# A change to a kernel

A Trainium2 kernel in raw Bass. Each change is traced through the code before it is run; then its result is given, and at the end why.

## The inputs

The reference program's inputs, by name, type and shape:

~~~text
x: float32 [32, 112, 256]
ctx_1024: float32 [32, 375, 256]
mask_BxS2_bk1: bool [32, 375]
L0_attn_q_a: float32 [16, 256, 64]
L0_attn_q_b: float32 [16, 64, 16]
L0_attn_k_a: float32 [16, 256, 64]
L0_attn_k_b: float32 [16, 64, 16]
L0_attn_v_w: float32 [256, 256]
L0_attn_v_b: float32 [256]
L0_attn_o_w: float32 [256, 256]
L0_attn_o_b: float32 [256]
L0_xattn_Wq: float32 [256, 512]
L0_xattn_Wkv: float32 [256, 1024]
L0_xattn_Wo: float32 [512, 256]
L0_xattn_ln_x_g: float32 [256]
L0_xattn_ln_x_b: float32 [256]
L0_xattn_ln_l_g: float32 [256]
L0_xattn_ln_l_b: float32 [256]
L0_xattn_ln_o_g: float32 [256]
L0_xattn_ln_o_b: float32 [256]
L0_ffn_router_w: float32 [256, 8]
L0_ffn_router_b: float32 [8]
L0_ffn_W1: float32 [8, 256, 128]
L0_ffn_b1: float32 [8, 128]
L0_ffn_W2: float32 [8, 128, 256]
L0_ffn_b2: float32 [8, 256]
L1_attn_W_DQ: float32 [256, 64]
L1_attn_W_UQ: float32 [64, 256]
L1_attn_W_QR: float32 [64, 128]
L1_attn_W_DKV: float32 [256, 64]
L1_attn_W_UK: float32 [64, 256]
L1_attn_W_UV: float32 [64, 256]
L1_attn_W_KR: float32 [256, 8]
L1_attn_W_O: float32 [256, 256]
L1_xattn_Wq: float32 [256, 256]
L1_xattn_Wk: float32 [256, 256]
L1_xattn_Wv: float32 [256, 256]
L1_xattn_Wo: float32 [256, 256]
L1_xattn_bo: float32 [256]
L1_ffn_wq: float32 [256, 256]
L1_ffn_wk: float32 [256, 256]
L1_ffn_wv: float32 [256, 256]
L1_ffn_wp: float32 [256, 256]
L1_ffn_wo: float32 [256, 256]
L1_ffn_ln1_g: float32 [256]
L1_ffn_ln1_b: float32 [256]
L1_ffn_ln2_g: float32 [256]
L1_ffn_ln2_b: float32 [256]
L1_ffn_sel_w: float32 [256, 32]
L1_ffn_keys: float32 [32, 256, 128]
L1_ffn_values: float32 [32, 128, 256]
~~~

## The kernel

This version passes the check below. Parts that the changes do not touch are left out, as marked.

~~~python
from contextlib import ExitStack
import numpy as np
import concourse.bass as bass
from concourse import mybir
F32 = mybir.dt.float32
U8 = mybir.dt.uint8
ACT = mybir.ActivationFunctionType
ALU = mybir.AluOpType
AX_X = mybir.AxisListType.X
P = 128
T = 112
D = 256
# ... lines 13 to 15 left out
SLOT = 32
# ... lines 17 to 22 left out
XH, XD = 8, 64
# ... lines 24 to 38 left out
CAUSAL_W = CONST["keep1T"][0]
# ... lines 40 to 47 left out
for _name, _width in (("earlier", T), ("upto", E1), ("slot0", E1), ("reply", 4 * K1), ("step", TOKENS // P), ("tile", PADDED), ("limit", TILES)):
# ... lines 49 to 51 left out
E0, K0 = 8, 2
# ... lines 53 to 118 left out
    def __init__(self, eng, sem, once=None):
        self.eng, self.sem, self.once = eng, sem, once
# ... lines 121 to 136 left out
    def link(self, ins):
        self.eng.wait_ge(self.sem, self.inc(ins))
# ... lines 139 to 142 left out
def over(eng, n, body, chain=None):
# ... lines 144 to 160 left out
def at_least(eng, sem, n):
    if not isinstance(n, int) or n > 0:
        eng.wait_ge(sem, n)
# ... lines 164 to 185 left out
def decoder(nc, t):
    NB = t["x"].shape[0]
    whole = ExitStack()
    with whole:
        def allocators(stack, tag):
            def sb(name, shape, dt=F32):
                return stack.enter_context(nc.sbuf_tensor(f"{tag}_{name}", shape, dt))
            def psum(name, shape=(P, 512)):
                return stack.enter_context(nc.psum_tensor(f"{tag}_{name}", list(shape), F32))
# ... lines 195 to 200 left out
            def sem(name):
                sems.append(nc.alloc_semaphore(f"{tag}_{name}"))
                return sems[-1]
            return sb, psum, sem
        sb, _, _ = allocators(whole, "g")
        X = sb("residual", [P, NB, D])
        C = sb("constants", [P, CONST_W])
        half = sb("minus_half", [P, 4])
        def const(name, parts=P):
            at, width = CONST[name]
            return C[0:parts, at:at + width]
        G = dict(NB=NB, X=X, constants=C, const=const, half=half, alloc=allocators, t=t)
        with ExitStack() as layer1:
# ... lines 214 to 220 left out
            W1, ahead = layer1_weights(nc, G, layer1)
            with ExitStack() as ffn:
                M = first_weights(nc, G, ffn, W1)
# ... lines 224 to 238 left out
def load_layer0(nc, G, stack, background):
    t, NB = G["t"], G["NB"]
    sb, _, sem = G["alloc"](stack, "w0")
# ... lines 242 to 260 left out
    with ExitStack() as own:
        sbt, psum, sem = G["alloc"](own, "p0")
        low = {n: (sbt(f"{n}a", [P, H // 2, D]), sbt(f"{n}b", [P, H // 2, 2 * HD])) for n in ("q", "k")}
        bank = [psum(f"bank{i}") for i in range(4)]
# ... lines 265 to 278 left out
        def _(act):
# ... lines 280 to 284 left out
            loads = [(G["constants"][:, 0:CAUSAL_W], t["constants"][:, 0:CAUSAL_W]),
# ... lines 286 to 335 left out
def frames(eng, NB, body, chain=None, ahead=AHEAD, behind=BEHIND, turns=2, unroll=None):
# ... lines 337 to 354 left out
def attention(nc, G, stack, cfg):
    NB, const = G["NB"], G["const"]
    plan = cfg.plan
    U = plan.units
    sb, psum, sem = G["alloc"](stack, cfg.tag)
# ... lines 360 to 404 left out
        chain = Chain(pool, pool_chain)
# ... lines 406 to 440 left out
    def _(act):
        cfg.act_start(act)
        def body(e, par):
            for s in range(U):
# ... lines 445 to 450 left out
                if unit(e, s, cfg.exp_lag):
# ... lines 452 to 458 left out
                    for h in range(nh):
                        cols = slice(h * wk, (h + 1) * wk)
                        ins = nc.scalar.activation(probs[u % 2][0:T, cols], src[0:T, cols], ACT.Exp, scale=cfg.scale,
                                                   bias=minus_top[0:T, u % 2, h:h + 1],
# ... lines 463 to 474 left out
        chain = Chain(dve, dve_chain, once=dve_once)
# ... lines 476 to 512 left out
        self.grouped, self.until, self.NB = grouped, until, NB
# ... lines 514 to 525 left out
def stream(nc, G, stack, cfg):
    NB, plan = G["NB"], cfg.plan
    sb, psum, sem = G["alloc"](stack, cfg.tag)
# ... lines 529 to 532 left out
    cfg.psum = psum
# ... lines 534 to 568 left out
        chain = Chain(dve, dve_chain, once=dve_once)
# ... lines 570 to 584 left out
        self.X, self.const = G["X"], G["const"]
        self.NB = G["NB"]
# ... lines 587 to 596 left out
    def allocate_norm(self, sb, sem, tag=""):
# ... lines 598 to 605 left out
        self.nc.gpsimd.tensor_tensor(n.rstd[0:T, :], n.var[0:T, :], self.G["half"][0:T, 0:1],
                                     ALU.pow).then_inc(n.rstd_ready, 1)
# ... lines 608 to 612 left out
        bank = ring.claim(pe, c, e)
# ... lines 614 to 674 left out
        bank = self.ring.claim(pe, c, body)
# ... lines 676 to 681 left out
        bank = self.ring.claim(pe, c, body)
# ... lines 683 to 690 left out
        bank = self.ring.claim(pe, c, body)
# ... lines 692 to 696 left out
        bank = self.ring.take(act, c, body)
        self.ring.freed(self.nc.scalar.activation(dst, src_of(bank), ACT.Copy), c)
class FirstDispatch:
    Q, SENT, ROOMS = 4, 28, 2
    GROUPED = ("gnorm", "gpow", "gscale", "gT0", "gT1", "route", "choose1", "rank", "choose2", "choose3")
    UNTIL = dict.fromkeys(("tag", "gcopy", "gs0", "gs1"), SENT)
    PE = ("gT0", "gT1", "route", "rank")
    ACT = ("gT0", "gT1", "route", "gcopy")
    DVE = ("gstats", "gnorm", "gscale", "route", "choose1", "choose2", "choose3", "tag")
    POOL = ("gpow", "gs0", "gs1")
    def __init__(self, nc, G, stack, M, W, W1):
        self.nc, self.G, self.M = nc, G, M
        sb, _, _ = G["alloc"](stack, "d0")
        Q, E, K, NB = self.Q, E0, K0, G["NB"]
# ... lines 711 to 714 left out
        self.gates = flat["rv"][:, 0:NB * E].rearrange("p (b e) -> p b e", e=E)
# ... lines 716 to 755 left out
    def room(self, b):
        return self.rows[0:T, K0 * (b % self.ROOMS):K0 * (b % self.ROOMS) + K0, :]
# ... lines 758 to 761 left out
            gp.tensor_tensor(self.rstd[0:T, :], self.var[0:T, :], self.G["half"][0:T, 0:self.Q], ALU.pow).then_inc(self.rstd_ready, 1)
# ... lines 763 to 775 left out
        nc, ring, phase, Q, E = self.nc, self.phase.ring, self.phase, self.Q, E0
        bank = ring.claim(pe, c, 0)
# ... lines 778 to 801 left out
        nc, phase, Q = self.nc, self.phase, self.Q
# ... lines 803 to 813 left out
    def dve(self, dve, name, b, c, chain):
        nc, ring, phase, Q, E, K = self.nc, self.phase.ring, self.phase, self.Q, E0, K0
        X, g = self.G["X"], b // Q
# ... lines 817 to 846 left out
        elif name == "choose1":
# ... lines 848 to 868 left out
            gates = self.gates[0:T, g * Q:(g + 1) * Q, :]
# ... lines 870 to 895 left out
class LatentAttention(Phase):
# ... lines 897 to 957 left out
            self.nc.gpsimd.tensor_tensor(self.crstd[0:CK, :], self.cvar[0:CK, :], self.G["half"][0:CK, 0:CC],
                                         ALU.pow).then_inc(self.crstd_ready, 1)
# ... lines 960 to 975 left out
    def pe(self, pe, name, b, par, c, body):
# ... lines 977 to 1016 left out
        elif name in ("s0", "s1", "s2", "s3"):
# ... lines 1018 to 1022 left out
            for i in range(2):
                half = slice(XD * i, XD * (i + 1))
# ... lines 1025 to 1036 left out
        elif name in ("heads0", "heads1"):
            bank = ring.claim(pe, c, body)
            half = int(name[5])
# ... lines 1040 to 1060 left out
    def act(self, act, name, b, par, c, body):
# ... lines 1062 to 1064 left out
        elif name in ("ctx0", "ctx1"):
            f = int(name[3])
            bank = ring.take(act, c, body)
            ring.freed(nc.scalar.activation(self.kv[:, f, 0:S2], bank[:, 0:S2], ACT.Identity,
                                            bias=W["lnx"][:, 1, f:f + 1], scale=W["lnx"][:, 0, f:f + 1]), c)
        elif name == "lat":
            bank = ring.take(act, c, body)
            for f in range(DC):
                ins = nc.scalar.activation(self.kv[:, f, S2:S2 + T], bank[:, f * T:(f + 1) * T], ACT.Identity,
                                           bias=W["lnl"][:, 1, f:f + 1], scale=W["lnl"][:, 0, f:f + 1])
            ring.freed(ins, c)
        elif name in ("q0", "q1"):
            half = slice(2 * int(name[1]), 2 * int(name[1]) + 2)
# ... lines 1078 to 1089 left out
        elif name in ("s0", "s1", "s2", "s3"):
            m = int(name[1])
            act.wait_ge(self.tops_ready, b * 4 + m + 1)
            for i in range(2):
                u = 2 * m + i
                nc.scalar.activation(self.probs[u % 6][0:T, :], self.held[m % 2][0:T, i, :], ACT.Exp, scale=self.scale,
                                     bias=self.minus_top[0:T, m % 2, i:i + 1],
# ... lines 1097 to 1101 left out
    def arrived(self, eng):
        eng.wait_ge(self.W["cross"]["loaded"], 16 * len(self.W["cross"]["loads"]))
# ... lines 1104 to 1112 left out
    def dve(self, dve, name, b, par, c, body, chain):
        nc, ring, X = self.nc, self.ring, self.X
# ... lines 1115 to 1117 left out
        elif name == "stats":
            self.norm_stats(self.norm, X[0:T, b, :], chain)
            dve.wait_ge(self.ctx_loaded[par], loads(b, par))
# ... lines 1121 to 1128 left out
        elif name in ("s0", "s1", "s2", "s3"):
            m = int(name[1])
            if m == 0:
                dve.wait_ge(self.mask_loaded[par], loads(b, par))
# ... lines 1133 to 1159 left out
        elif name in ("heads0", "heads1"):
            half = int(name[5])
# ... lines 1162 to 1183 left out
def load_context(W, G, sp, batches, before_reuse=None):
    def load(b, par, before=None):
# ... lines 1186 to 1189 left out
        sp.dma_start(W["mask"][par][0:T, :], G["t"]["mask"][b].partition_broadcast(T)).then_inc(W["mask_loaded"][par], 16)
# ... lines 1191 to 1200 left out
def loads(b, par):
# ... lines 1202 to 1211 left out
        bank = self.ring.claim(pe, c, body)
# ... lines 1213 to 1220 left out
        bank = self.ring.claim(pe, c, body)
# ... lines 1222 to 1227 left out
        bank = self.ring.claim(pe, c, body)
# ... lines 1229 to 1242 left out
        bank = self.ring.claim(pe, c, body)
# ... lines 1244 to 1249 left out
        bank = self.ring.claim(pe, c, body)
# ... lines 1251 to 1257 left out
        bank = self.ring.claim(pe, c, body)
# ... lines 1259 to 1271 left out
        bank = ring.take(dve, c, body)
# ... lines 1273 to 1278 left out
        bank = self.ring.take(dve, c, body)
        self.ring.freed(self.nc.vector.tensor_tensor(self.X[0:T, b, :], bank[0:T, 0:D], self.X[0:T, b, :], ALU.add), c)
class CausalAttention(Streamed):
# ... lines 1282 to 1303 left out
    def sync(self, sp):
# ... lines 1305 to 1315 left out
        sp.dma_start(slots[E0 * REGION:E0 * REGION + P, :], empty[:, :]).then_inc(self.G["emptied0"], 16)
    def soon_arrived(self, eng):
        eng.wait_ge(self.W["soon"]["loaded"], 16 * len(self.W["soon"]["loads"]))
# ... lines 1319 to 1356 left out
    def act(self, act, name, b, par, c, body):
# ... lines 1358 to 1381 left out
        elif name == "onT":
# ... lines 1383 to 1386 left out
            for f in range(DC):
                ins = nc.scalar.activation(self.normedT[:, f, :], bank[:, f * T:(f + 1) * T], ACT.Identity,
                                           bias=self.W["vb"][:, f:f + 1])
            ring.freed(ins, c)
    def dve(self, dve, name, b, par, c, body, chain):
        nc, ring, X = self.nc, self.ring, self.X
# ... lines 1393 to 1396 left out
        elif name == "scale":
            self.reuse(dve, "xT", b)
            self.norm_scale(dve, self.norm, b, self.xn[0:T, :], X[0:T, b, :]).then_inc(self.xn_ready, 1)
# ... lines 1400 to 1402 left out
        elif name == "bias":
            nc.vector.tensor_tensor(X[0:T, b, :], X[0:T, b, :], self.W["ob"][0:T, :], ALU.add).then_inc(self.x_biased, 1)
        elif name == "bound":
            dve.wait_ge(self.scored, b + 1)
            at_least(dve, self.exped, b)
            nc.vector.scalar_tensor_tensor(
                self.held[0:T, :, :].rearrange("t (j i) k -> t j (i k)", j=HS),
                self.scores[0:T, :].rearrange("t (j c) -> t j c", c=512)[:, :, 0:4 * T], -BIG,
                bc(self.const("keep0", T), 1, HS), ALU.max, ALU.min).then_inc(self.bounded, 1)
# ... lines 1412 to 1423 left out
class RotaryAttention(Streamed):
# ... lines 1425 to 1445 left out
    def sync(self, sp):
# ... lines 1447 to 1449 left out
        sp.wait_ge(late["loaded"], 16 * len(late["loads"]))
# ... lines 1451 to 1531 left out
    def dve(self, dve, name, b, par, c, body, chain):
        nc, ring, X, const = self.nc, self.ring, self.X, self.const
        if name == "stats":
            self.norm_stats(self.norm, X[0:T, b, :], chain)
        elif name == "scale":
            self.reuse(dve, "xT", b)
            self.norm_scale(dve, self.norm, b, self.xn[0:T, :], X[0:T, b, :]).then_inc(self.xn_ready, 1)
# ... lines 1539 to 1541 left out
        elif name == "bound":
            dve.wait_ge(self.scored, b + 1)
            at_least(dve, self.exped, b)
            nc.vector.scalar_tensor_tensor(self.clipped[0:T, :, :],
                                           self.scores[0:T, :].rearrange("t (a c) -> t a c", c=512)[:, :, 0:HG * T], -80.0,
                                           bc(const("keep1T", T), 1, HS), ALU.max, ALU.min).then_inc(self.clipped_ready, 1)
# ... lines 1548 to 1569 left out
class ContextAttention(Streamed):
# ... lines 1571 to 1602 left out
        NB, ctx = self.NB, self.G["t"]["ctx_1024"]
# ... lines 1604 to 1632 left out
    def set_up_tiles(self, pool):
        gp = self.nc.gpsimd
        for i in range(self.plan.turns):
            gp.tensor_copy(self.slots[i][:, :, 0:S2], bc(bc(self.const("row16"), 1, HG)[:, :, 0], 2, S2)).then_inc(self.set_up, 1)
# ... lines 1637 to 1651 left out
    def pe(self, pe, name, b, par, c, body):
        nc, ring, W = self.nc, self.ring, self.W
        slots = self.slots[par]
        if name in ("g0", "g1", "g2", "g3", "h0", "h1", "h2", "h3"):
            g, half = int(name[1]), "gh".index(name[0])
# ... lines 1657 to 1665 left out
            ins.then_inc(self.scored[half], 1)
# ... lines 1667 to 1777 left out
    def bank_free(self, pe, name, b):
# ... lines 1779 to 1782 left out
        else:
# ... lines 1784 to 1786 left out
            for half in range(2):
                pe.wait_ge(self.maxed[half], min(n, self.NB * HG) if isinstance(b, int) else n)
    def dve(self, dve, name, b, par, c, body, chain):
        nc, ring, X, const = self.nc, self.ring, self.X, self.const
        if name == "stats":
            self.norm_stats(self.norm, X[0:T, b, :], chain)
        elif name == "scale":
            self.reuse(dve, "xT", b)
            self.norm_scale(dve, self.norm, b, self.xn[0:T, :], X[0:T, b, :]).then_inc(self.xn_ready, 1)
            nc.vector.tensor_tensor(X[0:T, b, :], X[0:T, b, :], self.W["cb"][0:T, :], ALU.add).then_inc(self.x_biased, 1)
        elif name in ("g0", "g1", "g2", "g3", "h0", "h1", "h2", "h3"):
            g, half = int(name[1]), "gh".index(name[0])
            dve.wait_ge(self.scored[half], b * HG + g + 1)
            nc.vector.tensor_reduce(self.top[0:T, g, 2 * half:2 * half + 2],
                                    self.scores[0:T, 1024 * half:1024 * (half + 1)].rearrange("t (a c) -> t a c", c=512)[:, :, 0:S2],
                                    AX_X, ALU.max).then_inc(self.maxed[half], 1)
            if name == "h3":
                if isinstance(b, int) and b == 0:
                    dve.wait_ge(self.set_up, 3 * self.plan.turns + 1)
                for half in range(2):
                    dve.wait_ge(self.maxed[half], b * HG + HG)
# ... lines 1808 to 1835 left out
class Dispatch:
    Q, CHOSEN, SENT, ROOMS = 4, 28, 24, 3
    GROUPED = ("gnorm", "gpow", "gscale", "gT0", "gT1", "route", "choose1", "rank", "choose2", "choose3")
    UNTIL = {**dict.fromkeys(GROUPED + ("gstats",), CHOSEN), **dict.fromkeys(("tag", "gcopy", "gs0", "gs1", "gs2", "gs3"), SENT)}
    PE = ("gT0", "gT1", "route", "rank")
    ACT = ("gT0", "gT1", "route", "gcopy")
    DVE = ("gstats", "gnorm", "gscale", "choose1", "choose2", "choose3", "tag")
# ... lines 1843 to 1845 left out
        sb, _, _ = G["alloc"](layer1, "d2")
        Q, E, t = self.Q, E1, G["t"]
# ... lines 1848 to 1860 left out
        self.loads = [(self.flat["wp"][:, 0:TABLE_W - CONST_W], t["constants"][:, CONST_W:TABLE_W]),
                      (self.route[:], t["L1_ffn_sel_w"].rearrange("(c p) e -> p c e", p=P))]
# ... lines 1863 to 1867 left out
        Q = self.Q
# ... lines 1869 to 1879 left out
    def sync(self, sp):
        for dst, src in self.loads:
            sp.dma_start(dst, src).then_inc(self.loaded, 16)
        sp.wait_ge(self.loaded, 16 * len(self.loads))
    def arrived(self, eng):
        eng.wait_ge(self.loaded, 16 * len(self.loads))
# ... lines 1886 to 1894 left out
    def room(self, b):
        return self.rows[0:T, K1 * (b % self.ROOMS):K1 * (b % self.ROOMS) + K1, :]
    def pool(self, pool, name, b):
        gp = self.nc.gpsimd
        if name == "gpow":
            pool.wait_ge(self.var_ready, b // 4 + 1)
            gp.tensor_tensor(self.rstd[0:T, :], self.var[0:T, :], self.G["half"][0:T, 0:self.Q], ALU.pow).then_inc(self.rstd_ready, 1)
        else:
# ... lines 1903 to 1908 left out
            gp.indirect_dma_start(self.G["slots"][:, :], bass.IndirectOffsetOnAxis(self.slot_of[0:T, b, k:k + 1], 0),
                                  self.room(b)[:, k, :], None).then_inc(self.sent[b % self.ROOMS], 16)
# ... lines 1911 to 1914 left out
        nc, ring, phase, Q, E = self.nc, self.phase.ring, self.phase, self.Q, E1
        bank = ring.claim(pe, c, 0)
# ... lines 1917 to 1934 left out
            nc.tensor.matmul(bank[0:T, 0:Q * E], self.part("earlier", T), self.more[g % 2][0:T, :, :].rearrange("t q e -> t (q e)"),
                             start=True, stop=False)
# ... lines 1937 to 1939 left out
    def act(self, act, name, b, c):
        nc, ring, Q = self.nc, self.phase.ring, self.Q
# ... lines 1942 to 1954 left out
        elif name == "gcopy":
            self.landed(act, b)
            act.wait_ge(self.xn_ready, g + 1)
            nc.scalar.activation(self.room(b)[:, :, 0:D], bc(self.xn[b % 8][0:T, :], 1, K1), ACT.Copy).then_inc(self.copied, 1)
    def dve(self, dve, name, b, c, chain):
        nc, ring, phase, Q, E, K = self.nc, self.phase.ring, self.phase, self.Q, E1, K1
        S, g = self.G["S2"], b // Q
# ... lines 1962 to 2030 left out
class RelativeAttention(Streamed):
# ... lines 2032 to 2058 left out
        self.bias = [sb(f"bias{i}", [P, 2, 4, 2 * T]) for i in range(N)]
# ... lines 2060 to 2110 left out
            gp.tensor_tensor(self.rstd2[0:T, :], self.square[0:T, :], self.G["half"][0:T, 0:1],
                             ALU.pow).then_inc(self.rstd2_ready, 1)
# ... lines 2113 to 2153 left out
                    ins = nc.tensor.matmul(self.scores[0:T, at:at + RPW], self.q[par][rows, p, f, :], W["pT"][rows, f, :],
                                           start=True, stop=True)
# ... lines 2156 to 2168 left out
    def act(self, act, name, b, par, c, body):
        nc, ring = self.nc, self.ring
        if name == "xT":
            ln = self.W["rln"]
            bank = ring.take(act, c, body)
            for f in range(DC):
                ins = nc.scalar.activation(self.xT[par][:, f, :], bank[:, f * T:(f + 1) * T], ACT.Identity,
                                           bias=ln[:, 1, f:f + 1], scale=ln[:, 0, f:f + 1])
# ... lines 2177 to 2184 left out
        elif name in ("copy0", "copy1"):
# ... lines 2186 to 2188 left out
            nc.scalar.activation(self.by_position[0:T, f, :, :].rearrange("t (j p) r -> t j (p r)", p=2),
                                 self.scores[0:T, :].rearrange("t (j c) -> t j c", c=512)[:, :, 0:2 * RPW],
                                 ACT.Copy).then_inc(self.positioned[f], 1)
# ... lines 2192 to 2203 left out
    def dve(self, dve, name, b, par, c, body, chain):
        nc, ring, X, S = self.nc, self.ring, self.X, self.G["S2"]
        if name == "stats":
            self.norm_stats(self.norm, X[0:T, b, :], chain)
        elif name == "scale":
            chain.link(self.norm_scale(dve, self.norm, b, S[0:T, b, :], X[0:T, b, :]))
# ... lines 2210 to 2216 left out
        elif name == "q":
            bank = ring.take(dve, c, body)
            for p in range(2):
                ins = nc.vector.tensor_scalar(self.q[par][:, p, :, :].rearrange("p f t -> p (f t)"), bank[:, 0:DC * T],
                                              self.const("parity")[:, p:p + 1], None, ALU.mult)
            ring.freed(ins, c)
        elif name == "add":
# ... lines 2224 to 2227 left out
            nc.vector.tensor_tensor(self.biased[0:T, :, :].rearrange("t (j f p) k -> t j f (p k)", j=4, f=2),
                                    self.scores[0:T, :].rearrange("t (j c) -> t j c", c=512)[:, :, 0:4 * T].rearrange("t j (f k) -> t j f k", f=2),
                                    self.bias[par][0:T, :, :, :].rearrange("t f j k -> t j f k"), ALU.add).then_inc(self.added, 1)
# ... lines 2231 to 2244 left out
def layer1_weights(nc, G, stack):
    t = G["t"]
    sb, _, sem = G["alloc"](stack, "w1")
    W = dict(ac=sb("ac", [P, DC, P]), akr=sb("akr", [P, DC, P]), aq=sb("aq", [P, H * SLOT]),
             akc=sb("akc", [P, H * SLOT]), av=sb("av", [P, D]), ao=sb("ao", [P, DC, D]),
             cq=sb("cq", [P, DC, D]), ck=sb("ck", [P, DC, D]), cv=sb("cv", [P, DC, D]), co=sb("co", [P, DC, D]), cb=sb("cb", [P, D]),
             rq=sb("rq", [P, DC, D]), rk=sb("rk", [P, DC, D]), rv=sb("rv", [P, DC, D]), ro=sb("ro", [P, DC, D]),
             rln=sb("rln", [P, 2, DC]), pT=sb("pT", [P, DC, RPW]), wp=sb("wp", [P, DC, D]))
    R = 64
    rows = lambda name: t[name].rearrange("(c p) n -> p c n", p=P)
    loads = [(W["ac"][:, :, 0:R], rows("L1_attn_W_DQ")), (W["ac"][:, :, R:2 * R], rows("L1_attn_W_DKV")),
             (W["cv"][:], rows("x_vT")),
             (W["wp"][:], rows("L1_ffn_wp")), (W["ao"][:], rows("L1_attn_W_O"))] + columns(W["rln"], t["L1_ffn_ln1_g"], t["L1_ffn_ln1_b"])
    W["late"] = dict(loads=[(W[n][:], rows(f"L1_ffn_w{n[1]}")) for n in ("rq", "rk", "rv", "ro")], loaded=sem("late"))
    heads = lambda tile, a, b: tile[a:b, :].rearrange("p (h s) -> p h s", s=SLOT)
# ... lines 2260 to 2263 left out
    W["late"]["loads"].append((W["cb"][:], t["L1_xattn_bo"].partition_broadcast(P)))
    for name, source in (("cq", "x_qT"), ("ck", "x_kT")):
        for f in range(DC):
            for c in range(DC):
                for half in range(2):
                    at = c * P + 64 * half
                    src = t[source][f * P:(f + 1) * P, c * P:(c + 1) * P].rearrange("p (h i d) -> p h i d", i=2, d=8)
                    slots.append((W[name][:, f, at:at + 64].rearrange("p (h d) -> p h d", d=8), src[:, :, half, :]))
    for a in range(HS):
        slots.append((W["akr"][:, :, SLOT * a + HD:SLOT * a + HD + 8], rows("L1_attn_W_KR")))
    return W, dict(loads=loads + slots, zero=[W[n] for n in ("akr", "aq", "akc", "av")],
                   zeroed=sem("zeroed"), loaded=sem("loaded"))
def run_attention(nc, G, kind, W):
    with ExitStack() as stack:
        (stream if isinstance(kind, type) and issubclass(kind, (Streamed, LatentAttention)) else attention)(nc, G, stack, kind(nc, G, W))
# ... lines 2279 to 2290 stand in the diff
    return M
def columns(tile, gain, bias):
    return [(tile[:, i, c:c + 1], v.rearrange("(c p a) -> c p a", p=P, a=1)[c])
            for i, v in enumerate((gain, bias)) for c in range(DC)]
def first_experts(nc, G, M, W1, ahead):
    NB, X, const = G["NB"], G["X"], G["const"]
    E, K, Q, R, N = E0, K0, 4, 8, 6
    there = G["first"]
    LAST = NB // Q - 1
    assert there.SENT == LAST * Q
    slots, replies, spare = G["slots0"], G["replies0"], E * REGION
    weights, b2, part = M["weights"], M["b2"], there.part
    with ExitStack() as stack:
        sb, psum, sem = G["alloc"](stack, "m0")
        final = sb("final", [P, Q * K, D + 2])
        rows = sb("rows", [P, 2 * R, D + 2])
# ... lines 2307 to 2321 stand in the diff
        tile_turned, tile_ready, expert_ready = sem("tile_turned"), sem("tile_ready"), sem("expert_ready")
        hidden_full, hidden_ready, answered = sem("hidden_full"), sem("hidden_ready"), sem("answered")
        reply_ready, reply_listed = sem("reply_ready"), sem("reply_listed")
        gathered, added, positions = [sem(f"gathered{i}") for i in range(N)], sem("added"), sem("positions")
        chain_sem = sem("chain")
        block = stack.enter_context(nc.Block())
        @block.sync
        def _(sp):
# ... lines 2330 to 2343 left out
            for i in range(NB // 2):
                g = i % N
                at_least(sp, added, i - (N - 1))
                sp.dma_start(pairs[0:T, g, :, :],
# ... lines 2348 to 2353 stand in the diff
                for k in range(K):
                    pool.indirect_dma_start(slots[:, :], bass.IndirectOffsetOnAxis(there.slot_of[0:T, there.SENT + i, k:k + 1], 0),
                                            final[0:T, K * i + k, :], None).then_inc(sent, 16)
            for j in range(TILES0):
                pool.wait_ge(reply_ready, j + 1)
                pool.indirect_dma_start(replies[:, :], bass.IndirectOffsetOnAxis(reply_of[:, j:j + 1], 0),
                                        rows[:, R + j % R, 0:D], None).then_inc(replied[j % R], 16)
        @block.tensor
# ... lines 2362 to 2380 stand in the diff
            pe.wait_ge(tiled, 1)
            nc.tensor.matmul(bank[3][0:E, 0:1], part("upto0", E), tiles, start=True, stop=True).then_inc(ended, 1)
            gates_to_rows(2)
            bias(1)
            pe.wait_ge(listed, 1)
            nc.tensor.matmul(bank[2][0:1, 0:PADDED0], ones[0:E, 0:1], passed, start=True, stop=True).then_inc(placed, 1)
            nc.tensor.matmul(bank[3][0:1, 0:PADDED0], weight, passed, start=True, stop=True).then_inc(placed, 1)
            for g in range(2, NB // Q):
                if g + 1 < NB // Q:
                    gates_to_rows(g + 1)
                bias(g)
            def turn(j):
                pe.wait_ge(loaded[j % R], 16 * (j // R + 1))
                at_least(pe, tile_ready, j - 1)
                for f in range(DC):
                    ins = nc.tensor.transpose(bank[4 + j % 2][:, f * P:(f + 1) * P], rows[:, j % R, f * P:(f + 1) * P], const("ident"))
                ins.then_inc(tile_turned, 1)
# ... lines 2398 to 2404 left out
                ins.then_inc(hidden_full, 1)
            def down(j):
                pe.wait_ge(hidden_ready, j + 1)
# ... lines 2408 to 2417 stand in the diff
                    turn(j + 2)
                if j + 1 < TILES0:
                    up(j + 1)
                down(j)
            for later in (ahead, G["tables"]):
                pe.wait_ge(later["loaded"], 16 * len(later["loads"]))
            pos = const("pe").rearrange("p (f r) -> p f r", f=DC)
            for g in range(DC):
                for f in range(DC):
                    ins = nc.tensor.matmul(bank[2 + g][:, 0:RPW], W1["wp"][:, f, g * P:(g + 1) * P], pos[:, f, :],
                                           start=(f == 0), stop=(f == DC - 1))
                ins.then_inc(positions, 1)
        @block.scalar
# ... lines 2431 to 2438 stand in the diff
            for g in range(NB // Q):
                gates_rows(g)
            def hide(j):
                act.wait_ge(hidden_full, j + 1)
                at_least(act, answered, j - 1)
                nc.scalar.activation(hidden[j % 2][:, :], bank[6 + j % 2][:, 0:P], ACT.Gelu,
                                     bias=expert[j % 3][:, 2 * D:2 * D + 1]).then_inc(hidden_ready, 1)
            def reply(j):
# ... lines 2447 to 2449 left out
                nc.scalar.activation(rows[:, R + j % R, 0:D], bank[j % 2][:, 0:D], ACT.Copy,
# ... lines 2451 to 2454 left out
                    hide(j + 1)
                reply(j)
        @block.vector
# ... lines 2458 to 2472 stand in the diff
            chain.link(nc.vector.tensor_reduce(tiles, steps, AX_X, ALU.add))
            nc.vector.tensor_scalar(weight, tiles, -float(P), float(REGION), ALU.mult, ALU.add).then_inc(tiled, 1)
            add_bias(0)
            dve.wait_ge(ended, 1)
            chain.link(nc.vector.tensor_copy(ends, bank[3][0:E, 0:1]))
            nc.vector.tensor_scalar(passed, part("tile0", E), ends, None, ALU.is_ge).then_inc(listed, 1)
            add_bias(1)
            dve.wait_ge(placed, 2)
            nc.vector.tensor_scalar(table[0:1, 0, :], bank[2][0:1, 0:PADDED0], float(E - 1), None, ALU.min).then_inc(tabled, 1)
            chain.link(nc.vector.scalar_tensor_tensor(place, part("tile0", 1), float(P), bank[3][0:1, 0:PADDED0], ALU.mult, ALU.add))
# ... lines 2483 to 2488 stand in the diff
                at_least(dve, answered, j - 2)
                nc.vector.tensor_copy(expert[j % 3][:, :],
                                      weights[:, bass.ds(which, 1), :].rearrange("p e n -> p (e n)")).then_inc(expert_ready, 1)
# ... lines 2492 to 2500 left out
                        table[0:1, 0, j:j + R], engines=(mybir.EngineType.DVE,), min_val=0, max_val=E - 1,
                        skip_runtime_bounds_check_because="the table's entries are bounded where they are written")
                bring(j, experts)
            for g in range(DC):
                dve.wait_ge(positions, g + 1)
                nc.vector.tensor_copy(W1["pT"][:, g, :], bank[2 + g][:, 0:RPW])
            dve.wait_ge(bias_added, NB // 2)
            for i in range(NB // 2):
                dve.wait_ge(gathered[i % N], 16 * (i // N + 1))
                view = X[0:T, 2 * i:2 * i + 2, :]
                chain.link(nc.vector.tensor_tensor(view, view, pairs[0:T, i % N, :, 0:D], ALU.add))
                nc.vector.tensor_tensor(view, view, pairs[0:T, i % N, :, D:2 * D], ALU.add).then_inc(added, 1)
def routed_experts(nc, G, layer1, W1):
    t, NB, X, S, const = G["t"], G["NB"], G["X"], G["S2"], G["const"]
    E, K, Q = E1, K1, 4
    there = G["dispatch"]
    LAST = NB // Q - 1
    NH, ROOM = (NB - there.SENT) // 2, 3
    assert there.CHOSEN == LAST * Q and there.SENT == there.CHOSEN - Q
    R = 12
    slots, replies, spare = G["slots"], G["replies"], E * REGION
    with ExitStack() as stack:
        sb, psum, sem = G["alloc"](stack, "m1")
        weights, route, ln = sb("weights", [P, E, 512]), there.route, there.ln
# ... lines 2525 to 2530 left out
        slot_of, reply_of = there.slot_of, sb("reply_of", [P, TILES], mybir.dt.int32)
        table = sb("table", [P, 2, PADDED], mybir.dt.int32)
        flat = {n: W1[n][:].rearrange("p c n -> p (c n)") for n in ("rq", "rk", "rv", "ro", "wp", "co", "ao")}
        quarter = lambda n, i: flat[n][:, i * Q * E:(i + 1) * Q * E].rearrange("p (q e) -> p q e", e=E)
        score, more, equal, run = (quarter("rq", i) for i in range(4))
        again, held, taken = quarter("rk", 0), there.held, quarter("rk", 3)
# ... lines 2537 to 2540 left out
        expert = [W1["aq"], W1["akc"], sb("expert2", [P, 512])]
        tileT = [W1[n][:].rearrange("p c n -> p (c n)")[:, 0:D] for n in ("cq", "ck")]
        hidden = [W1["cv"][:, i, 0:P] for i in range(2)]
        part = there.part
        bank = [psum(f"bank{i}") for i in range(8)]
# ... lines 2546 to 2556 left out
        chain_sem, once = sem("chain"), sem("once")
# ... lines 2558 to 2565 left out
        def room(h):
            return 8 * (h % ROOM)
        @block.sync
        def _(sp):
            for c in range(DC):
                sp.dma_start(weights[:, :, c * P:(c + 1) * P], keys[c]).then_inc(larges_loaded, 16)
            sp.dma_start(weights[:, :, DC * P:512], t["L1_ffn_values"].rearrange("e f d -> f e d")).then_inc(larges_loaded, 16)
# ... lines 2573 to 2592 left out
        def _(pool):
# ... lines 2594 to 2597 left out
            def power():
                pool.wait_ge(var_ready, 1)
                nc.gpsimd.tensor_tensor(rstd[0:T, :], var[0:T, :], G["half"][0:T, 0:Q], ALU.pow).then_inc(rstd_ready, 1)
            def send(h):
                pool.wait_ge(copied, h + 1)
                pool.wait_ge(tagged, h + 1)
                for i in range(2):
                    for k in range(K):
                        pool.indirect_dma_start(slots[:, :], bass.IndirectOffsetOnAxis(slot_of[0:T, there.SENT + 2 * h + i, k:k + 1], 0),
                                                rows[0:T, room(h) + 4 * i + k, :], None).then_inc(sent[h % ROOM], 16)
# ... lines 2608 to 2615 left out
        def _(pe):
            pe.wait_ge(restart_set, 3)
            pe.wait_ge(xn_ready, 1)
            for f in range(DC):
                for i in range(Q):
                    ins = nc.tensor.transpose(bank[f][:, i * T:(i + 1) * T], xn[0:T, i, f * P:(f + 1) * P],
                                              const("ident", T)[:, 0:T])
# ... lines 2623 to 2630 left out
            nc.tensor.matmul(bank[3][0:T, 0:Q * E], part("earlier", T), more[0:T, :, :].rearrange("t q e -> t (q e)"),
                             start=True, stop=False)
# ... lines 2633 to 2644 left out
                    ins = nc.tensor.transpose(bank[4 + j % 2][:, f * P:(f + 1) * P], rows[:, j % R, f * P:(f + 1) * P], const("ident"))
# ... lines 2646 to 2669 left out
        def _(act):
# ... lines 2671 to 2702 left out
            for b in range(NB):
                act.wait_ge(added, b + 1)
                act.dma_start(t["out"][b], X[0:T, b, :]).then_inc(stored, 16)
            act.wait_ge(stored, 16 * NB)
        @block.vector
        def _(dve):
# ... lines 2709 to 2712 left out
            def add_stream(g):
                these = slice(g * Q, (g + 1) * Q)
                nc.vector.tensor_tensor(X[0:T, these, :], X[0:T, these, :], S[0:T, these, :], ALU.add).then_inc(summed, 1)
# ... lines 2716 to 2728 left out
            for h in (0, 1):
                i, gate = reply_rows(h)
                nc.vector.tensor_copy(gate, there.gate[0:T, i:i + 2, :].rearrange("t q k -> t (q k)")).then_inc(tagged, 1)
# ... lines 2732 to 2790 left out
            def bring(j, experts):
                which = experts[j % R]
                at_least(dve, answered, j - 2)
                nc.vector.tensor_copy(expert[j % 3][:],
                                      weights[:, bass.ds(which, 1), :].rearrange("p e n -> p (e n)")).then_inc(expert_ready, 1)
# ... lines 2796 to 2811 left out
            for b in range(NB):
# ... lines 2813 to 2816 left out
                nc.vector.tensor_tensor(X[0:T, b, :], X[0:T, b, :], groups[:, g, D:2 * D], ALU.add).then_inc(added, 1)
# ... lines 2818 to 2843 left out
~~~

## The check

Each version is built for the chip and then run in the instruction-level simulator with its race detector on. The run must end, and the outputs must be finite and agree with the reference within bounds. A version can fail by a data race, a semaphore race, a deadlock, NaN or inf, wrong values, a read of memory that it has not written, or a refusal by the build. The simulator fills memory that was never written with NaN and refuses most reads of bytes that still belong to an earlier tile.

## Change 1, to the kernel above

~~~diff
--- before.py
+++ after.py
@@ -2279,12 +2279,12 @@
 def first_weights(nc, G, stack, W1):
     t = G["t"]
     sb, _, sem = G["alloc"](stack, "e0")
-    b2 = W1["pT"][:].rearrange("p c r -> p (c r)")[0:E0, 0:D]
+    b2 = W1["pT"][:].rearrange("p c r -> p (c r)")[:, 0:D]
     M = dict(weights=sb("weights", [P, E0, 2 * D + 1]), route=sb("route", [P, DC, E0]), rb=sb("rb", [P, E0]),
              b1=sb("b1", [P, E0]), b2=b2)
     loads = [(M["route"][:], t["L0_ffn_router_w"].rearrange("(c p) e -> p c e", p=P)),
-             (M["rb"][:], t["L0_ffn_router_b"].partition_broadcast(P)), (b2, t["L0_ffn_b2"]),
-             (M["b1"][:], t["b1T"])]
+             (M["rb"][:], t["L0_ffn_router_b"].partition_broadcast(P)), (M["b1"][:], t["b1T"])]
+    loads += [(b2[SLOT * i:SLOT * i + E0, :], t["L0_ffn_b2"]) for i in range(4)]
     loads += [(M["weights"][:, :, c * P:(c + 1) * P], t["L0_ffn_W1"].rearrange("e (c p) f -> c p e f", p=P)[c]) for c in range(DC)]
     loads.append((M["weights"][:, :, D:2 * D], t["L0_ffn_W2"].rearrange("e f d -> f e d")))
     M["everything"] = dict(loads=loads, zero=[], loaded=sem("everything"))
@@ -2307,15 +2307,19 @@
         pairs = sb("pairs", [P, N, 2, K * D])
         expert = [sb(f"expert{i}", [P, 2 * D + 1]) for i in range(3)]
         tileT, hidden = [sb(f"tileT{i}", [P, D]) for i in range(2)], [sb(f"hidden{i}", [P, P]) for i in range(2)]
-        gatesT = [sb(f"gatesT{i}", [P, Q * T]) for i in range(2)]
+        spread = sb("spread", [P, NB, SLOT])
+        gatesT = sb("gatesT", [P, NB // Q, T])
         reply_of = sb("reply_of", [P, TILES0], mybir.dt.int32)
         table = sb("table", [P, 2, PADDED0], mybir.dt.int32)
         small, ones = there.small, there.ones
         steps, tiles, weight, ends, counts = small[0:E, 0:28], small[0:E, 28:29], small[0:E, 29:30], small[0:E, 30:31], small[0:E, 31:32]
         passed, place = small[0:E, 32:32 + PADDED0], small[0:1, 96:96 + PADDED0]
-        bank = [psum(f"bank{i}") for i in range(8)]
+        four = psum("four", (P, 4 * 512))
+        bank = [psum(f"bank{i}") for i in range(4)] + [four[:, 512 * i:512 * (i + 1)] for i in range(4)]
+        biases = [four[0:T, 1024 * i:1024 * (i + 1)].rearrange("t (q c) -> t q c", c=512)[:, :, 0:D] for i in range(2)]
         copied, tagged, sent = sem("copied"), sem("tagged"), sem("sent")
         counted, tiled, ended, listed, placed, tabled = (sem(n) for n in ("counted", "tiled", "ended", "listed", "placed", "tabled"))
+        gates_zeroed, gates_spread = sem("gates_zeroed"), sem("gates_spread")
         gates_turned, gates_ready = sem("gates_turned"), sem("gates_ready")
         bias_ready, bias_added = sem("bias_ready"), sem("bias_added")
         loaded, replied = [sem(f"loaded{i}") for i in range(R)], [sem(f"replied{i}") for i in range(R)]
@@ -2348,6 +2352,7 @@
                              replies[2 * i * T * K:2 * (i + 1) * T * K, :].rearrange("(b t k) d -> t b (k d)", b=2, k=K)).then_inc(gathered[g], 16)
         @block.gpsimd
         def _(pool):
+            pool.memset(spread[:, :, :], 0.0).then_inc(gates_zeroed, 1)
             pool.wait_ge(tagged, 1)
             for i in range(Q):
                 pool.wait_ge(copied, i + 1)
@@ -2360,34 +2365,33 @@
                                         rows[:, R + j % R, 0:D], None).then_inc(replied[j % R], 16)
         @block.tensor
         def _(pe):
-            def gates_to_rows(g):
-                at_least(pe, gates_ready, g - 1)
+            def gates_to_rows(half):
                 for i in range(Q):
-                    ins = nc.tensor.transpose(bank[4 + g % 2][0:E, i * T:(i + 1) * T], there.gates[0:T, g * Q + i, :],
+                    g = Q * half + i
+                    ins = nc.tensor.transpose(bank[half][:, i * T:(i + 1) * T], spread[0:T, g * Q:(g + 1) * Q, :].rearrange("t q e -> t (q e)"),
                                               const("ident", T)[:, 0:T])
                 ins.then_inc(gates_turned, 1)
             def bias(g):
-                pe.wait_ge(gates_ready, g + 1)
+                pe.wait_ge(gates_ready, g // Q + 1)
                 for h in range(2):
-                    at_least(pe, bias_added, 2 * (g - 1) + h + 1)
-                    for i in (2 * h, 2 * h + 1):
-                        ins = nc.tensor.matmul(bank[6 + h][0:T, (i - 2 * h) * D:(i - 2 * h + 1) * D], gatesT[g % 2][0:E, i * T:(i + 1) * T],
-                                               b2, start=True, stop=True)
+                    at_least(pe, bias_added, 2 * g + h - 1)
+                    for i in range(2):
+                        group = slice(SLOT * (2 * h + i), SLOT * (2 * h + i) + E)
+                        ins = nc.tensor.matmul(biases[h][:, i, :], gatesT[group, g, :], b2[group, :], start=True, stop=True)
                     ins.then_inc(bias_ready, 1)
             nc.tensor.matmul(bank[2][0:E, 0:1], there.held[(LAST + 1) % 2][0:T, 0, :], ones[0:T, 0:1], start=True, stop=True).then_inc(counted, 1)
+            pe.wait_ge(gates_spread, 1)
             gates_to_rows(0)
             gates_to_rows(1)
             bias(0)
+            bias(1)
             pe.wait_ge(tiled, 1)
             nc.tensor.matmul(bank[3][0:E, 0:1], part("upto0", E), tiles, start=True, stop=True).then_inc(ended, 1)
-            gates_to_rows(2)
-            bias(1)
+            bias(2)
             pe.wait_ge(listed, 1)
             nc.tensor.matmul(bank[2][0:1, 0:PADDED0], ones[0:E, 0:1], passed, start=True, stop=True).then_inc(placed, 1)
             nc.tensor.matmul(bank[3][0:1, 0:PADDED0], weight, passed, start=True, stop=True).then_inc(placed, 1)
-            for g in range(2, NB // Q):
-                if g + 1 < NB // Q:
-                    gates_to_rows(g + 1)
+            for g in range(3, NB // Q):
                 bias(g)
             def turn(j):
                 pe.wait_ge(loaded[j % R], 16 * (j // R + 1))
@@ -2408,10 +2412,9 @@
                 at_least(pe, reply_ready, j - 1)
                 nc.tensor.matmul(bank[j % 2][:, 0:D], hidden[j % 2][:, :], expert[j % 3][:, D:2 * D],
                                  start=True, stop=True).then_inc(answered, 1)
-            pe.wait_ge(gates_ready, NB // Q)
+            pe.wait_ge(bias_added, NB // 2)
             turn(0)
             turn(1)
-            pe.wait_ge(bias_added, NB // 2)
             up(0)
             for j in range(TILES0):
                 if j + 2 < TILES0:
@@ -2429,15 +2432,19 @@
                 ins.then_inc(positions, 1)
         @block.scalar
         def _(act):
-            def gates_rows(g):
-                act.wait_ge(gates_turned, g + 1)
-                at_least(act, bias_ready, 2 * (g - 1))
-                nc.scalar.activation(gatesT[g % 2][0:E, :], bank[4 + g % 2][0:E, 0:Q * T], ACT.Copy).then_inc(gates_ready, 1)
-            for i in range(Q):
+            def gates_rows(half):
+                act.wait_ge(gates_turned, half + 1)
+                nc.scalar.activation(gatesT[:, Q * half:Q * (half + 1), :].rearrange("p g t -> p (g t)"), bank[half][:, 0:Q * T],
+                                     ACT.Copy).then_inc(gates_ready, 1)
+            def room(i):
                 nc.scalar.activation(final[0:T, K * i:K * (i + 1), 0:D], bc(there.xn[LAST % 2 * 4 + i][0:T, :], 1, K),
                                      ACT.Copy).then_inc(copied, 1)
-            for g in range(NB // Q):
-                gates_rows(g)
+            room(0)
+            room(1)
+            gates_rows(0)
+            gates_rows(1)
+            room(2)
+            room(3)
             def hide(j):
                 act.wait_ge(hidden_full, j + 1)
                 at_least(act, answered, j - 1)
@@ -2458,31 +2465,33 @@
         def _(dve):
             chain = Chain(dve, chain_sem)
             chain.start(0)
-            chain.link(nc.vector.tensor_copy(weights[:, :, 2 * D], M["b1"][:, :]))
             nc.vector.tensor_reduce(final[0:T, :, D + 1], there.match[0:T].rearrange("t q k e -> t (q k) e"), AX_X, ALU.add)
             nc.vector.tensor_scalar(final[0:T, :, D], part("reply0", T), float(there.SENT * T * K), None, ALU.add).then_inc(tagged, 1)
             def add_bias(g):
                 for h in range(2):
-                    i = g * Q + 2 * h
+                    these = X[0:T, g * Q + 2 * h:g * Q + 2 * h + 2, :]
                     dve.wait_ge(bias_ready, 2 * g + h + 1)
-                    nc.vector.tensor_tensor(X[0:T, i:i + 2, :], bank[6 + h][0:T, :].rearrange("t (q d) -> t q d", q=2), X[0:T, i:i + 2, :],
-                                            ALU.add).then_inc(bias_added, 1)
+                    nc.vector.tensor_tensor(these, biases[h], these, ALU.add).then_inc(bias_added, 1)
+            dve.wait_ge(gates_zeroed, 1)
+            nc.vector.tensor_copy(spread[0:T, :, 0:E], there.gates[0:T, :, :]).then_inc(gates_spread, 1)
             dve.wait_ge(counted, 1)
             chain.link(nc.vector.tensor_copy(counts, bank[2][0:E, 0:1]))
             chain.link(nc.vector.tensor_scalar(steps, part("step0", E), counts, None, ALU.is_lt))
             chain.link(nc.vector.tensor_reduce(tiles, steps, AX_X, ALU.add))
             nc.vector.tensor_scalar(weight, tiles, -float(P), float(REGION), ALU.mult, ALU.add).then_inc(tiled, 1)
             add_bias(0)
+            add_bias(1)
             dve.wait_ge(ended, 1)
             chain.link(nc.vector.tensor_copy(ends, bank[3][0:E, 0:1]))
             nc.vector.tensor_scalar(passed, part("tile0", E), ends, None, ALU.is_ge).then_inc(listed, 1)
-            add_bias(1)
+            add_bias(2)
             dve.wait_ge(placed, 2)
             nc.vector.tensor_scalar(table[0:1, 0, :], bank[2][0:1, 0:PADDED0], float(E - 1), None, ALU.min).then_inc(tabled, 1)
             chain.link(nc.vector.scalar_tensor_tensor(place, part("tile0", 1), float(P), bank[3][0:1, 0:PADDED0], ALU.mult, ALU.add))
             nc.vector.tensor_scalar(table[0:1, 1, :], place, float(spare), None, ALU.min).then_inc(tabled, 1)
-            for g in range(2, NB // Q):
+            for g in range(3, NB // Q):
                 add_bias(g)
+            chain.link(nc.vector.tensor_copy(weights[:, :, 2 * D], M["b1"][:, :]))
             dve.wait_ge(tabled, 2)
             def bring(j, experts):
                 which = experts[j % R]
~~~

### Trace

1. Hunks in order.
 - `first_weights`: `b2` becomes all 128 partitions of the first 256 columns of `pT`. One load becomes four, at partitions 0, 32, 64 and 96, and `b1` moves before them.
 - Allocation: `spread` [128, 32, 32] is added, `gatesT` becomes [128, 8, 112], PSUM tensor `four` becomes `bank[4..7]`, with `biases` views and semaphores `gates_zeroed` and `gates_spread`.
 - Pool: a memset of `spread`.
 - PE: `gates_to_rows` and `bias` are rewritten and bias calls reordered. The final wait on `gates_ready` goes and the `bias_added` wait moves before `turn(0)`.
 - ACT: two large gate copies, interleaved with four `room` copies.
 - DVE: the `b1` copy moves late, the `spread` copy is new, and `add_bias` moves and reads `biases`.

2. Sizes. `assert there.SENT == LAST * Q` with `SENT = 28` and `Q = 4` gives `LAST = 7`, so 32 batches and 8 groups. Two halves of four groups cover all eight.

3. Loads. `b2[SLOT * i:SLOT * i + E0, :]` is 8 by 256, matching the bias table that the old 8-row `b2` took. The list grows from its old length by three entries. Could a waiter hold a stale count? The other printed waits for load lists use `16 * len(...)`. The waiter on `everything` is left out. Whether left-out scratch also uses `pT` rows 32 and up is not shown either.

4. Does the late rewrite of `pT` overtake the bias reads? DVE copies into `W1["pT"]` only after `positions`. The PE matmuls that raise it come after every bias matmul, and the Trainium skill states on its TensorE page that matmuls complete in program order. The write is therefore ordered.

5. Space. The old pair of `gatesT` took 2 × 1792 = 3584 bytes a partition. The new one takes 8 × 112 × 4 = 3584, and `spread` adds 32 × 32 × 4 = 4096. The SBUF total cannot be formed from the printed lines. PSUM is 8192 bytes for `four` plus four banks of 2048, which makes 16384, the full eight banks as before. With `four` first, its 512-column slices fall on bank boundaries.

6. The new gate chain, first trip. Pool: `pool.memset(spread[:, :, :], 0.0).then_inc(gates_zeroed, 1)`. DVE: `dve.wait_ge(gates_zeroed, 1)`, then the copy into columns 0:8 of each slot with `gates_spread`. PE: `pe.wait_ge(gates_spread, 1)`. Does PE read unwritten or unordered bytes? It reads `spread[0:T, ...]`; columns 8 to 31 come from the memset, ordered through DVE's wait. `there.gates` was formerly read by PE at the same early point without a printed wait, so its readiness rests on code before this block; the DVE read falls after the same block entry. The Pool operand is SBUF, which is legal.

7. Transposes. Input is [112, 4 × 32 = 128], identity 112 by 112, output [128, 112] at `i * T`. Four outputs fill 448 of 512 columns of `bank[0]`, then `bank[1]`. All 128 partitions are written, so ACT's `[:, 0:Q * T]` read is initialised. Partition 32q + e holds the gate of batch 4g + q and expert e, with `gatesT[:, g, :]` selecting the group. `group = slice(SLOT * (2 * h + i), ... + E)` picks the right batch.

8. Bias operands. Both sides start at 32(2h+i), that is 0, 32, 64 or 96, which are legal row-tile starts. Shapes are [8, 112] and [8, 256] into [112, 256], 1 KiB inside one bank. Can two row tiles hit one bank, which raises a PSUM collision? Row tile r writes `four` columns from 512r, so bank 4 + r, in every group. Each tile keeps its own bank, and `start=True` in separate banks cannot disturb a neighbour.

9. Reuse counts. `at_least(pe, bias_added, 2 * g + h - 1)`: for g=0 no wait; g=1 h=0 needs 1 and h=1 needs 2; g=4 needs 7 and 8; g=7 needs 13 and 14. The add of (g−1, h) raises the count to 2(g−1)+h+1, the same number. `bias_ready` is 2g+h+1 on both sides. `gates_ready` is needed at 1 for groups 0–3 and at 2 for 4–7, matching ACT's two increments. Half 1 of `gatesT` is written while half 0 is read; those bytes are disjoint.

10. Does any cycle arise? PE issues `counted`, waits on `gates_spread`, and turns both halves. ACT does `room(0)`, `room(1)`, then waits `gates_turned` at 1 and 2. PE's `bias(1)` needs `add_bias(0)`. DVE reaches that after `counted` and `tiled`, neither of which needs PE beyond `counted`. DVE then does `add_bias(1)`, waits `ended`; PE gives `ended` after `bias(1)` and `tiled`. PE's `bias(2)` needs counts 3 and 4, from `add_bias(1)`. DVE's `listed` precedes `add_bias(2)`, which needs only `bias(2)`. PE issues `placed` next, then bias 3 to 7 against adds 3 to 7. DVE increments total 16, releasing `pe.wait_ge(bias_added, NB // 2)`. Pool's sends need `tagged` and four `copied`; ACT still gives all four. The order closes.

11. Bank reuse after the removed `gates_ready` wait. `bank[0]` and `bank[1]` are next written by `down`. `bias(4)` already waited for `gates_ready` 2, which covers both ACT reads. `turn(0)` writes bank 4, `turn(1)` bank 5, `up` banks 6 and 7, all after count 16, so no DVE read remains. `bank[2]` and `bank[3]` keep their former waits.

12. DVE operands. `biases[h]` is [112, 2, 256] with a 512 step, spanning two banks of the same partition; `these` is [112, 2, 256] of `X`. Only one input is from PSUM, and output is fp32 SBUF.

13. The moved `b1` copy. It writes column 2D of `weights`. First reader is `bring`, later on DVE, and `chain.link` waits for completion first. Between the old and new places no printed line reads that column. `tagged` still follows the two `final` writes on the same engine as before.

14. Weighing. No printed line yields a fault. The riskiest new access is the four-row-tile bias write into `biases[h]` while DVE drains it. The count `2 * g + h - 1` and the one-bank-per-row-tile layout close it. Remaining doubt is in unseen lines: SBUF space, a partial wait on `everything`, and other users of `pT`. The forecast is a pass.

Verdict before the run: it passes the check (chance of passing: 85 in 100).

### Result

The version passed the check. It also gave the right result on a Trainium2 chip.

## Why change 1 passed

A near version failed with a data race:

~~~text
PsumBankConflict: PSUM bank conflict (core 0): DVE READ(m0_four) and the earlier PE WRITE(m0_four) both use PSUM bank 0, partitions 0-31, and nothing orders them: the earlier instruction is PE instruction #5818 and engine DVE is only synchronized with PE instructions through #5815.
Prior Instruction I-14485 :  PE Matmult wait:S[m0_gates_ready]>=2 out=[dt.float32@m0_four_set+256:[[2048, 112], [1, 256]]] in=[dt.float32@w1_pT_set:[[448, 8], [1, 256]], dt.float32@m0_gatesT1_set:[[112, 8], [1, 112]]] start_tensor_calc=True stop_tensor_calc=True tile_size=(32, 128) tile_position=(0, 0) 
[cut]
~~~

From that version to this one (the hunks that bear on the fault; 6 others are left out):

~~~diff
--- before.py
+++ after.py
@@ -2317,5 +2317,5 @@
         four = psum("four", (P, 4 * 512))
         bank = [psum(f"bank{i}") for i in range(4)] + [four[:, 512 * i:512 * (i + 1)] for i in range(4)]
-        biases = four[0:T, :].rearrange("t (q c) -> t q c", c=512)
+        biases = [four[0:T, 1024 * i:1024 * (i + 1)].rearrange("t (q c) -> t q c", c=512)[:, :, 0:D] for i in range(2)]
         copied, tagged, sent = sem("copied"), sem("tagged"), sem("sent")
         counted, tiled, ended, listed, placed, tabled = (sem(n) for n in ("counted", "tiled", "ended", "listed", "placed", "tabled"))
@@ -2366,16 +2366,18 @@
         @block.tensor
         def _(pe):
-            def gates_to_rows(g):
-                at_least(pe, gates_ready, g - 1)
-                nc.tensor.transpose(bank[g % 2][:, 0:T], spread[0:T, g * Q:(g + 1) * Q, :].rearrange("t q e -> t (q e)"),
-                                    const("ident", T)[:, 0:T]).then_inc(gates_turned, 1)
+            def gates_to_rows(half):
+                for i in range(Q):
+                    g = Q * half + i
+                    ins = nc.tensor.transpose(bank[half][:, i * T:(i + 1) * T], spread[0:T, g * Q:(g + 1) * Q, :].rearrange("t q e -> t (q e)"),
+                                              const("ident", T)[:, 0:T])
+                ins.then_inc(gates_turned, 1)
             def bias(g):
-                pe.wait_ge(gates_ready, g + 1)
-                at_least(pe, bias_added, g - 1)
-                for i in range(Q):
-                    group = slice(SLOT * i, SLOT * i + E)
-                    ins = nc.tensor.matmul(biases[:, i, (g % 2) * D:(g % 2 + 1) * D], gatesT[g % 2][group, :], b2[group, :],
-                                           start=True, stop=True)
-                ins.then_inc(bias_ready, 1)
+                pe.wait_ge(gates_ready, g // Q + 1)
+                for h in range(2):
+                    at_least(pe, bias_added, 2 * g + h - 1)
+                    for i in range(2):
+                        group = slice(SLOT * (2 * h + i), SLOT * (2 * h + i) + E)
+                        ins = nc.tensor.matmul(biases[h][:, i, :], gatesT[group, g, :], b2[group, :], start=True, stop=True)
+                    ins.then_inc(bias_ready, 1)
             nc.tensor.matmul(bank[2][0:E, 0:1], there.held[(LAST + 1) % 2][0:T, 0, :], ones[0:T, 0:1], start=True, stop=True).then_inc(counted, 1)
             pe.wait_ge(gates_spread, 1)
@@ -2465,7 +2469,8 @@
             nc.vector.tensor_scalar(final[0:T, :, D], part("reply0", T), float(there.SENT * T * K), None, ALU.add).then_inc(tagged, 1)
             def add_bias(g):
-                these = X[0:T, g * Q:(g + 1) * Q, :]
-                dve.wait_ge(bias_ready, g + 1)
-                nc.vector.tensor_tensor(these, biases[:, :, (g % 2) * D:(g % 2 + 1) * D], these, ALU.add).then_inc(bias_added, 1)
+                for h in range(2):
+                    these = X[0:T, g * Q + 2 * h:g * Q + 2 * h + 2, :]
+                    dve.wait_ge(bias_ready, 2 * g + h + 1)
+                    nc.vector.tensor_tensor(these, biases[h], these, ALU.add).then_inc(bias_added, 1)
             dve.wait_ge(gates_zeroed, 1)
             nc.vector.tensor_copy(spread[0:T, :, 0:E], there.gates[0:T, :, :]).then_inc(gates_spread, 1)
~~~

The easiest place to break is PE refilling a `four` bank while DVE still drains it. The deciding rule, in the PSUM page and in the message, is that two engines must not use one bank and quadrant unordered, even at disjoint columns.

The near version put even and odd groups in the two column halves of the same banks: `biases[:, i, (g % 2) * D:(g % 2 + 1) * D]`, guarded by `at_least(pe, bias_added, g - 1)`. For g = 1 that asks for 0, so nothing waits. The message's write carries `gates_ready` >= 2 and offset 256, which is `bias(1)`, i = 0, in bank 0. The DVE read is likely `add_bias(0)`, which waited only for `bias(0)`. The near version's call order is not printed; if it is that of the kernel above, the ids fit: #5815 would be the last matmul of `bias(0)`, then the `ended` matmul, the transpose, and #5818.

In the passing version each half owns two banks, `four[0:T, 1024 * i:1024 * (i + 1)]`, and the guard is `at_least(pe, bias_added, 2 * g + h - 1)`. The add of group g − 1, half h, raises the count to 2(g − 1) + h + 1, the same number. So a refill waits for exactly the read that used those two banks, while the other half may still be drained in other banks. The near version on a chip: not run.

The trace in hindsight. The forecast was right. Step 9 decided it: its counts 1 and 2 for g = 1, 7 and 8 for g = 4, 13 and 14 for g = 7 recount correctly, and each equals the value the matching add leaves. Step 8 gives each row tile its own bank, which also recounts. Steps 3, 5, 6 and 11 leaned partly on left-out lines: who waits on `everything`, other users of `pT`, the SBUF total, when `there.gates` is ready, and the body of `up`. The pass settles for the simulator that space suffices and that these hide no reported fault; the chip run, stated separately, gave the right result.

To carry over. When PE fills PSUM for another engine to drain in turns, check the reuse count by bank rather than by columns: the wait before a refill must cover the last read of that bank.
